# A change to a kernel

A Trainium2 kernel in raw Bass. Each change is traced through the code before it is run; then its result is given, and at the end why.

## The inputs

From the reference program:

~~~python
kernel_name = 'mk_audio_tower_d1_tok_audfeat256_r4_a49ae5'
~~~

The reference program's inputs, by name, type and shape:

~~~text
x: float32 [32, 4, 250]
L0_tok_W1: float32 [64, 4]
L0_tok_b1: float32 [64]
L0_tok_W2: float32 [64, 64]
L0_tok_b2: float32 [64]
L0_tok_W3: float32 [64, 4]
L0_tok_b3: float32 [64]
L0_tok_W4: float32 [64, 64]
L0_tok_b4: float32 [64]
L0_attn_e: float32 [4, 512, 64]
L0_attn_p: float32 [512, 64]
L0_attn_ln_scale: float32 [64]
L0_attn_W_q: float32 [8, 64, 64]
L0_attn_W_k: float32 [8, 64, 64]
L0_attn_W_v: float32 [8, 64, 64]
L0_attn_W_o: float32 [64, 512]
L0_attn_gamma: float32 [1, 8, 1, 1]
L0_ffn_gate_w: float32 [64, 16]
L0_ffn_gate_b: float32 [16]
L0_ffn_w1: float32 [16, 64, 128]
L0_ffn_b1: float32 [16, 128]
L0_ffn_w2: float32 [16, 128, 64]
L0_ffn_b2: float32 [16, 64]
L0_ffn_gamma: float32 [64]
L0_ffn_beta: float32 [64]
~~~

## The kernel

This version passes the check below. Parts that the changes do not touch are left out, as marked.

~~~python
from contextlib import ExitStack
import numpy as np
import concourse.bass as bass
from concourse import mybir
ALU = mybir.AluOpType
ACT = mybir.ActivationFunctionType
AX = mybir.AxisListType
F32 = mybir.dt.float32
F32R = mybir.dt.float32r
BF16 = mybir.dt.bfloat16
ds = bass.ds
B, D_IN, L = 32, 4, 250
D = 64
H = 8
E = 16
F = 128
G = 16
R = 128 // E
STEPS = 8
T = L // 2
PAIRS = B // 2
C = 2 * L
CH = 4
NCHUNK = PAIRS * CH
LANES = 4
ROUNDS = 2
LP = PAIRS // (ROUNDS * LANES)
EPS = 1e-5
BIG = 3.0e38
PARTS = 3
XROWS = PARTS * PARTS * D_IN
AROWS = XROWS + PARTS
HALF = 64
XK = HALF + AROWS
ONES2 = 1.0019378662109375
Q_ROW, ONE_ROW, K_ROW, S_ROWS = 64, 80, 96, 112
C_IDENT = 0
C_W1, C_W2, C_MS1, C_MS2 = 128, 129, 130, 131
C_IND = 132
C_II = C_IND + H
C_COLS = C_II + D
def constants():
# ... lines 43 to 53 left out
    c[:, C_II:C_II + D] = np.tile(np.eye(D), (2, 1))
# ... lines 55 to 58 left out
def build(nc, cst, xin, xparts, acws, w24, wqT, wkT, wvT, woT, wq, wk, gam, lns,
          gw, gb, w1, b1, w2, b2, fg, fb, out):
    with ExitStack() as ctx:
        def sb(name, shape, dt=F32):
            return ctx.enter_context(nc.sbuf_tensor(name, shape, dt))
        def sem(name):
            return ctx.enter_context(nc.semaphore(name))
        def f32(ap):
            return ap.bitcast(F32)
        bank = [ctx.enter_context(nc.psum_tensor(f"bank{i}", [128, 512], F32)) for i in range(8)]
# ... lines 69 to 106 left out
        def phase(*tensors):
            with ExitStack() as scope:
                return [[scope.enter_context(nc.sbuf_tensor(f"{name}{j}", shape, dt)) for j in range(n)]
                        for name, n, shape, dt in tensors]
        (x_in,), (x_res,), (x_part,), (wqv_sb,), (wko_sb,), (wraw,), (b1m,), (b2p,), (awt,), (awr,), (xa,), st_a, st_b, sh0, sh1, \
            miu, (xw,) = phase(
            ("x_in", 1, [128, 2, L], F32), ("x_res", 1, [128, 2, L], F32), ("x_part", 1, [128, 2, PARTS, L], BF16),
            ("wqv_sb", 1, [128, H, D], F32), ("wko_sb", 1, [128, H, 64], F32),
            ("wraw", 1, [128, 4, H * D], F32), ("b1m", 1, [128, G], F32), ("b2p", 1, [128, G, D], F32),
            ("awt", 1, [XK, 3, 2, D], F32), ("awr", 1, [XK, 2, 2, D], BF16),
# ... lines 117 to 159 left out
        def full(t):
            return t[tuple(slice(None) for _ in t.shape)]
        def gate_count(p, n):
            first = min(n, 13) + max(0, n - 16)
            return n if p == 0 else GATE + (p - 1) * (GATE - 3) + first
        def wait(eng, s, value):
            if not (isinstance(value, int) and value <= 0):
                eng.wait_ge(s, value)
        W_LOADS = [(wqv_sb[0:64, :, :], wqT), (wko_sb[0:64, :, :], wkT),
                   (wqv_sb[64:128, :, :], wvT), (wko_sb[64:128, :, :], woT)]
        S_LOADS = [(c_sb, cst), (acws_sb, acws)]
        A_LOADS = [(w24_sb, w24), (gam_sb, gam)]
        B_LOADS = [(wraw[:, 0, :], wq), (wraw[:, 1, :], wk), (lns_sb, lns), (gw_sb, gw), (gb_sb, gb),
                   (w1_sb, w1), (b1_sb, b1), (w2_sb, w2), (b2raw, b2), (fg_sb, fg), (fb_sb, fb)]
        def steps(step, first):
            for p in range(first, PAIRS + 2):
                step(p, p % 2, 0 <= p - 2, 0 <= p - 1 < PAIRS, p < PAIRS, p + 1 < PAIRS)
        def first_step(p):
            return p == 1
        def lane_step(t):
            return t % LANES, t // LANES
        def units_at(t):
            return [(k, s) for k, (at, s) in enumerate(FIRST_UNITS) if at == t]
        def lane_out(j):
            return bank[2 * j + 1][0:T, :].rearrange("p (c a d) -> p a c d", c=CH, a=2)
        def tokens_a(j, i):
            return h_all[:, 2 * LANES * CH * i:2 * LANES * CH * (i + 1), :]\
                .rearrange("p (a k c) d -> p a k c d", a=2, k=LANES)[:, :, j, :, :]
        def is_g(k):
            return k >= 8 and k % 2 == 0
        def unit_bank(k):
            return bank[2 + UNIT_BANKS[UNIT_ORDER.index(k)]]
        def ev_count(p, k):
            return 16 * p + (k if p == 0 else UNIT_ORDER.index(k)) + 1
        def units(v):
            return UNIT_ORDER[slice(0, 0) if v == 0 else slice(3 * (v - 1), 3 * v) if v < 3 else slice(2 * v, 2 * v + 2)]
        def valid(q):
            return 0 <= q < PAIRS
        def wait_read(eng, q, g):
            n_act = sum(k <= g for k in ACT_GROUPS)
            if g in ACT_GROUPS:
                wait(eng, c_relu, len(ACT_GROUPS) * q + n_act)
            else:
                wait(eng, c_gated, (G - len(ACT_GROUPS)) * q + g + 1 - n_act)
        def wait_gated(eng, q, g):
            if g in ACT_GROUPS:
                wait(eng, c_gatep, len(ACT_GROUPS) * q + sum(k <= g for k in ACT_GROUPS))
            else:
                wait_read(eng, q, g)
        def up_bank(g):
            return bank[4 + g % 4]
        def replicate(eng, dst, half, rev, p0, n, s, d0):
            cols = slice(p0 * C, (p0 + n) * C)
            src = xparts[rev, :, :].rearrange("p (d c) -> (p d) c", d=D_IN)[:, cols]
            eng.dma_start(dst[half:half + XROWS, d0 * C:(d0 + n) * C],
                          src.unsqueeze(1).to_broadcast([PARTS * D_IN, PARTS, n * C])).then_inc(s, 16)
        def replicas(eng, i, halves):
            for half in halves:
                replicate(eng, xa, half, 1 if half else 0, 2 * LANES * i, 2 * LANES, a_xa[i], 2 * LANES * i)
            for half in halves:
                replicate(eng, xw, half, 0 if half else 1, 2 * LANES * i + LANES, LANES, a_xw[i], LANES * i)
        def wait_scratch(eng):
            eng.wait_ge(a_scr, 16 * PARTS)
            eng.wait_ge(s_prepg, PREP_GX)
            eng.wait_ge(a_ones, 1)
        def spread_count(p):
            return 32 + 64 * p
        def wait_spread(eng, p, u):
            if u >= 2:
                eng.wait_ge(b_dup[u - 2], spread_count(p))
            elif p > 1:
                eng.wait_ge(b_dup[u + 2], spread_count(p - 1))
        def wait_low(eng, p, u):
            if u >= 2:
                eng.wait_ge(b_low[u - 2], 32 * p)
            elif p > 1:
                eng.wait_ge(b_low[u + 2], 32 * (p - 1))
# ... lines 237 to 250 left out
            def spread(p, j, u):
                sp.wait_ge(b_ev, ev_count(p, 8 + 2 * u))
                wait(sp, b_sc, 16 * (p - 1))
                for a in range(2):
                    for rows in (slice(0, 64), slice(64, 128)):
                        sp.dma_start(f32(m1[j][rows, 2 * u + a, :]), f32(mtop[u % 2][64 * a:64 * a + 64, :]))\
                            .then_inc(b_dup[u], 16)
                sp.wait_ge(b_gl, 4 * p + u + 1)
                for a in range(2):
                    sp.dma_start(f32(m2[j][0:64, 2 * u + a, :]), f32(mlow[u % 2][64 * a:64 * a + 64, :]))\
                        .then_inc(b_low[u], 16)
            def duplicate(p, j, u):
                if p > 0:
                    spread(p, j, u)
                    return
                sp.wait_ge(b_ev, 16 * p + 9 + 2 * u)
                for a in range(2):
                    sp.dma_start(f32(m1[j][64 - 64 * a:128 - 64 * a, 2 * u + a, :]),
                                 f32(m1[j][64 * a:64 * a + 64, 2 * u + a, :])).then_inc(b_dup[u], 16)
            def step_b(p, j, old2, old, new, ln):
                if new:
                    duplicate(p, j, 0)
                    duplicate(p, j, 1)
                    sp.wait_ge(b_s2, p + 1)
                    wait(sp, b_sc, 16 * (p - 1))
                    for k in range(2):
                        sp.dma_start(f32(m2[j][ONE_ROW + k:ONE_ROW + k + 1, :, :]),
                                     f32(s2[j][Q_ROW + k * H:Q_ROW + (k + 1) * H, :])).then_inc(b_row, 16)
                    duplicate(p, j, 2)
                    duplicate(p, j, 3)
# ... lines 281 to 293 left out
            def done(ins):
                count[0] += 1
                ins.then_inc(s_prepg, 1)
                gp.wait_ge(s_prepg, count[0])
# ... lines 298 to 341 left out
            def wide(t):
                return t.unsqueeze(2).to_broadcast([T, CH, D])
            def centred(p, s_out):
                gp.tensor_tensor(hc[:, :, :], h_all[:, ds(p * CH, CH), :], wide(aggr[:, :, 0]), ALU.subtract)\
                    .then_inc(s_out, 1)
# ... lines 347 to 363 left out
            def b_tokens(p):
                gp.wait_ge(b_inv, 7 * p + 7)
                centred(p, b_hc)
                gp.wait_ge(b_hc, p + 1)
                gp.tensor_tensor(z[:, :, :], hc[:, :, :], wide(inv[:, 6, :]), ALU.mult).then_inc(b_z, 1)
                gp.wait_ge(b_z, p + 1)
                wait(gp, b_xt, p)
                gp.tensor_tensor(xn[:, :, :, :], z[:, :, :].unsqueeze(2).to_broadcast([T, CH, 2, D]),
                                 lns4, ALU.mult).then_inc(b_xn, 1)
# ... lines 373 to 416 left out
            def gate_group(q, g):
                n = len(ACT_GROUPS) * q + ACT_GROUPS.index(g)
                gp.wait_ge(c_relu, n + 1)
                gp.wait_ge(c_wbs, q + 1)
                wait(gp, c_dn, 8 * q + g // 2 - 3)
                gp.tensor_tensor(gated[g % 8][:, :], relu_sb[n % 3][:, :], wb[q % 2][:, :], ALU.mult).then_inc(c_gatep, 1)
            def c_total(q):
                gp.wait_ge(c_yl, q + 1)
                gp.wait_ge(c_yh, q + 1)
                wait(gp, c_f, q)
                gp.tensor_tensor(y_moe[:, :], y_low[:, :], y_high[:, :], ALU.add).then_inc(c_y, 1)
# ... lines 428 to 470 left out
            def evac(j, i, k):
                act.wait_ge(a_mm[j], i * STEPS + k + 1)
                ps = bank[2 * j][:, 0:C].rearrange("p (b l) -> p b l", b=2)
                if k < STEPS - 1:
                    act.activation(st_a[j][:, :, 1:L + 1], ps, ACT.Relu).then_inc(a_sa[j], 1)
                else:
                    wait(act, a_c[j], i)
                    act.activation(sh0[j][0:64, :, 1:L], ps[0:64, :, 0:L - 1], ACT.Relu)
                    act.activation(sh1[j][64:128, :, 0:L - 1], ps[64:128, :, L - 2::-1], ACT.Relu)\
                        .then_inc(a_sa[j], 1)
# ... lines 481 to 493 left out
            def round_b(p, j):
                act.wait_ge(b_xt, p + 1)
                wait(act, b_s1, p)
                act.activation(rnd1[:, :], bank[0][:, 0:C], ACT.Copy).then_inc(b_rnd, 1)
                wait(act, b_sc, 16 * (p - 1))
                act.activation(s2[j][0:64, :], bank[0][0:64, 0:C], ACT.Copy).then_inc(b_rnd, 1)
            def round_rows(p):
                act.wait_ge(b_qt, p + 1)
                wait(act, b_s2, p)
                act.activation(rnd2[64:S_ROWS, :], bank[0][64:S_ROWS, 0:C], ACT.Copy).then_inc(b_rnd2, 1)
# ... lines 504 to 522 left out
            def first_pair(t):
                if t == FIRST_TOKENS:
                    act.wait_ge(s_prepg, PREP_G)
                    act.wait_ge(b_xt, 1)
                    act.activation(rnd1[:, :], bank[0][:, 0:C], ACT.Copy).then_inc(b_rnd, 1)
                    act.wait_ge(b_rnd, 1)
                    act.activation(s2[0][0:64, :], f32(rnd1[0:64, :]), ACT.Copy).then_inc(b_rnd, 1)
                for k, s in units_at(t):
                    unit(0, 0, k, bank[2 * lane_step(s)[0]])
                if t == FIRST_ROWS:
                    round_rows(0)
# ... lines 534 to 537 left out
            def evac_y(p, b):
                act.wait_ge(b_pv, 8 * p + 4 * b + 4)
                wait(act, b_f, p)
                act.activation(y_att[b][:, :], bank[1][:, 0:L], ACT.Copy).then_inc(b_y, 1)
            def step_b(p, j, old2, old, new, ln):
                def exps(v, c):
                    n = 2 * v + c
                    n += 16 * (p - 1)
                    act.wait_ge(b_sc, n + 1)
                    wait(act, b_pv, 8 * (p - 1) + v + 1 - PROBS)
                    act.activation(prob[(8 * (p - 1) + v) % PROBS][:, :, c, :], bank[5 + n % 3][0:T, 0:C].rearrange("p (h l) -> p h l", h=2),
                                   ACT.Exp).then_inc(b_exp, 1)
# ... lines 550 to 582 left out
            def step_b_tail(p, j, old2, old, new, ln):
                if p == PAIRS + 1:
                    evac_y(p - 2, 1)
                else:
                    step_b(p, j, old2, old, new, ln)
            def tokens_c(q):
                act.wait_ge(c_xt, q + 1)
                if q < 2:
                    act.wait_ge(b_dup[q + 2], spread_count(PAIRS - 1))
                act.activation(cs1[q % 3][:, :], bank[2][:, 0:C], ACT.Copy).then_inc(c_s1, 1)
            def normed(q):
                act.wait_ge(c_inv, 3 * q + 3)
                wait(act, c_xt, q)
                wait(act, c_half, q - 3)
                for c in range(CH):
                    last = act.activation(cxn[q % 4][:, c, :, :], h_all[:, q * CH + c, :].unsqueeze(1).to_broadcast([T, 2, D]),
                                          ACT.Identity, bias=cnb[:, 0, c:c + 1], scale=cinv[:, 0, c:c + 1])
                last.then_inc(c_hn, 1)
            def result(q):
                act.wait_ge(c_inv, 3 * (q + 4) + 3)
                wait(act, c_gres, 2 * q - 1)
                for c in range(CH):
                    last = act.activation(yz[:, 0, c, :], yt[:, c, :], ACT.Identity, bias=cnb[:, 1, c:c + 1],
                                          scale=cinv[:, 1, c:c + 1])
                last.then_inc(c_yz, 1)
            def gate_weights(p):
                act.wait_ge(c_gate, gate_count(p, GATE_D))
                if p == 0:
                    act.activation(top[:, 7, :], top[:, 6, :], ACT.Exp).then_inc(c_e, 1)
                else:
                    act.activation(top[:, 9, :], top[:, 6, :], ACT.Sigmoid, scale=-1.0)
                    act.activation(top[:, 10, :], top[:, 6, :], ACT.Sigmoid).then_inc(c_e, 1)
            def token_weights(p):
                act.wait_ge(c_wt, p + 1)
                wait(act, c_gated, (G - len(ACT_GROUPS)) * (p - 1))
                wait(act, c_gatep, len(ACT_GROUPS) * (p - 1))
                act.activation(wb[p % 2][:, :], bank[3][:, 0:C], ACT.Copy).then_inc(c_wbs, 1)
            def slot_c(p, v):
                q = p - 1
                if v == 3 and valid(p - 2):
                    act.wait_ge(c_dn, 8 * (p - 2) + 8)
                    wait(act, c_y, p - 2)
                    act.activation(y_low[:, :], bank[0][:, 0:C], ACT.Copy).then_inc(c_yl, 1)
                    if p - 2 < PAIRS - 1:
                        act.activation(y_high[:, :], bank[1][:, 0:C], ACT.Copy).then_inc(c_yh, 1)
                if v == 4 and valid(p):
                    gate_weights(p)
                for g in (2 * v, 2 * v + 1):
                    if valid(q) and g in ACT_GROUPS:
                        n = len(ACT_GROUPS) * q + ACT_GROUPS.index(g)
                        act.wait_ge(c_up, 8 * q + v + 1)
                        wait(act, c_gatep, n - 2)
                        act.activation(relu_sb[n % 3][:, :], up_bank(g)[:, 0:C], ACT.Relu, bias=b1_sb[:, g:g + 1])\
                            .then_inc(c_relu, 1)
                if v == 1 and valid(p + 1):
                    normed(p + 1)
                if v == 5 and 0 <= p - 3 < PAIRS - 1:
                    result(p - 3)
                if v == 3 and valid(p + 1):
                    tokens_c(p + 1)
                if v == 6 and valid(p):
                    token_weights(p)
# ... lines 645 to 649 left out
        def _(dve):
            count = [0]
            def done(ins):
                count[0] += 1
                ins.then_inc(s_prep, 1)
                dve.wait_ge(s_prep, count[0])
# ... lines 656 to 675 left out
            def weights():
                dve.wait_ge(ld_a, 16 * len(A_LOADS))
                dve.tensor_scalar(g2[:, :], gam_sb[:, :], 2.0, None, ALU.mult)
                dve.tensor_scalar(gneg[:, :], gam_sb[:, :], -1.0, None, ALU.mult)
                done(dve.tensor_scalar(cap_lo[:, :], gam_sb[:, :], 0.0, None, ALU.is_lt))
                done(dve.tensor_scalar(cap_hi[:, :], cap_lo[:, :], BIG, 1.0, ALU.mult, ALU.add))
                dve.wait_ge(s_wprod, 1)
                dve.tensor_tensor(wraw[:, 2, :].rearrange("p (h d) -> p h d", h=H),
                                  bank[6][:, :].rearrange("p (h d) -> p h d", h=H),
                                  g2[:, :].unsqueeze(2).to_broadcast([128, H, D]), ALU.mult)
                done(dve.tensor_copy(wraw[:, 3, :], bank[7][:, :]))
                assert count[0] == PREP_W
            def evac(j, i, k):
                dve.wait_ge(a_mm[j], i * STEPS + k + 1)
                ps = bank[2 * j + 1][:, 0:C].rearrange("p (b l) -> p b l", b=2)
                if k < STEPS - 1:
                    dve.tensor_scalar(st_b[j][:, :, 1:L + 1], ps, 0.0, None, ALU.max).then_inc(a_sb[j], 1)
                else:
                    wait(dve, a_c[j], i)
                    dve.tensor_scalar(sh1[j][0:64, :, 1:L], ps[0:64, :, 0:L - 1], 0.0, None, ALU.max)
                    dve.tensor_scalar(sh0[j][64:128, :, 0:L - 1], ps[64:128, :, L - 2::-1], 0.0, None, ALU.max)\
                        .then_inc(a_sb[j], 1)
# ... lines 698 to 710 left out
            def norm(p, s_ln):
                norm_stats(p, s_ln)
                norm_aggr(p, s_ln)
            def norm_stats(p, s_ln):
                for c in range(CH):
                    last = dve.bn_stats(stats[:, c, :], h_all[:, ds(p * CH + c, 1), :])
                last.then_inc(s_ln, 1)
            def norm_aggr(p, s_ln):
                dve.wait_ge(s_ln, 2 * p + 1)
                wait(dve, b_xn if s_ln is b_ln else c_hn, p)
                dve.memset(spare[:, :], 0.0)
                for c in range(CH):
                    last = dve.bn_aggr(aggr[:, c, :], stats[:, c, :])
                last.then_inc(s_ln, 1)
            def stack_b(p, j):
                dve.wait_ge(b_rnd, 2 * p + (2 if p else 1))
                wait(dve, b_sc, 16 * (p - 1))
                dve.scalar_tensor_tensor(s1[j][:, :], f32(rnd1[:, :]), c_sb[:, C_MS1:C_MS1 + 1],
                                         bank[0][:, 0:C], ALU.mult, ALU.add).then_inc(b_s1, 1)
            def stack_rows(p, j):
                dve.wait_ge(b_rnd2, p + 1)
                dve.scalar_tensor_tensor(s2[j][64:S_ROWS, :], f32(rnd2[64:S_ROWS, :]),
                                         c_sb[64:S_ROWS, C_MS2:C_MS2 + 1], bank[0][64:S_ROWS, 0:C],
                                         ALU.mult, ALU.add).then_inc(b_s2, 1)
            def square_sum(p, n):
                if n == 0:
                    wait(dve, b_qkw, 2 * p)
                dve.wait_ge(b_sum, 8 * p + n + 1)
                dve.tensor_reduce(qk[:, n // 2, n % 2, :], sq2[n % 2][:, :, :], AX.X, ALU.add).then_inc(b_red, 1)
            def low_part(p, j, k, src):
                dve.wait_ge(b_ev, ev_count(p, k))
                if p > 0:
                    u = (k - 8) // 2
                    wait_low(dve, p, u)
                    dve.tensor_tensor(mlow[u % 2][:, :], src[:, 0:C], f32(mtop[u % 2][:, :]), ALU.subtract)\
                        .then_inc(b_gl, 1)
                    return
                for a in range(2):
                    rows, h = slice(64 * a, 64 * a + 64), k - 8 + a
                    last = dve.tensor_tensor(m2[j][0:64, h, :], src[rows, 0:C], f32(m1[j][rows, h, :]), ALU.subtract)
                last.then_inc(b_gl, 1)
# ... lines 752 to 775 left out
            def residual(p, k):
                rows = h_all[:, ds(p * CH, CH), :]
                part = bank[0][0:T, :].rearrange("p (c a d) -> p c a d", c=CH, a=2)[:, :, k, :]
                if k == 0:
                    dve.wait_ge(b_f, p + 1)
                    dve.tensor_tensor(z2[:, :, :], part, rows, ALU.add).then_inc(b_half, 1)
                else:
                    dve.wait_ge(b_half, p + 1)
                    dve.tensor_tensor(rows, part, z2[:, :, :], ALU.add).then_inc(b_res, 1)
            def step_b(p, j, old2, old, new, ln):
                def caps(v, hh):
                    h = (2 * v + hh) % H
                    dve.wait_ge(b_exp, 16 * (p - 1) + 2 * v + 2)
                    part = prob[(8 * (p - 1) + v) % PROBS][:, hh, :, :]
                    dve.tensor_scalar(part, part, cap_hi[0:T, h:h + 1], cap_lo[0:T, h:h + 1], ALU.min, ALU.max)\
                        .then_inc(b_cap, 1)
                def unit(k):
                    if 2 <= k < 8:
                        square_sum(p, k - 2)
                    if is_g(k):
                        low_part(p, j, k, unit_bank(k))
                if p == PAIRS - 1:
                    wait(dve, b_xn, PAIRS)
                    c_stats(0)
                    c_aggr(0)
                if ln:
                    norm_stats(p + 1, b_ln)
                    norm_aggr(p + 1, b_ln)
                for v in range(8):
                    if new and v == 0 and not first_step(p):
                        stack_b(p, j)
                    rest = list(units(v)) if new else []
                    for c in range(2):
                        if old2 and v == 3 and c == 0:
                            residual(p - 2, 1)
                        if rest and v < 7:
                            unit(rest.pop(0))
                        if old:
                            caps(v, c)
                    for k in rest:
                        unit(k)
                    if v == 2 and old2:
                        residual(p - 2, 0)
                    if new and v == 4:
                        square_sum(p, 6)
                        square_sum(p, 7)
                        stack_rows(p, j)
                    if p == PAIRS:
                        start_c(v)
            def start_c(v):
                if v >= 2:
                    for g in (2 * v - 4, 2 * v - 3):
                        group_c(0, g)
            def c_stats(q):
                for c in range(CH):
                    last = dve.bn_stats(stats[:, c, :], h_all[:, q * CH + c, :])
                last.then_inc(c_ln, 1)
            def c_aggr(q):
                dve.wait_ge(c_ln, 2 * q + 1)
                wait(dve, c_inv, 3 * q)
                for c in range(CH):
                    last = dve.bn_aggr(cagg[:, 0, c, :], stats[:, c, :])
                last.then_inc(c_ln, 1)
            def step_b_tail(p, j, old2, old, new, ln):
                if p == PAIRS + 1:
                    pass
                else:
                    step_b(p, j, old2, old, new, ln)
            def gate_step(p, n):
                def done(ins):
                    ins.then_inc(c_gate, 1)
                def wide(t):
                    return t.unsqueeze(2).to_broadcast([T, CH, E])
                dsc = desc[:, :].unsqueeze(1).to_broadcast([T, CH, E])
                if n == 0:
                    dve.wait_ge(c_lg, p + 1)
                else:
                    dve.wait_ge(c_gate, gate_count(p, n - 1 if n == GATE_D else n))
                if n == 0:
                    parts = bank[3][0:T, 0:CH * E].rearrange("p (c e) -> p c e", c=CH)
                    done(dve.tensor_tensor(lg[:, 0, :, :], parts, gb_sb[:, :].unsqueeze(1).to_broadcast([T, CH, E]),
                                           ALU.add))
                k, src = (0, lg[:, 0, :, :]) if n < 7 else (1, lg[:, 3, :, :])
                if n in (1, 7):
                    done(dve.tensor_reduce(top[:, 2 * k, :], src, AX.X, ALU.max))
                if n in (2, 9):
                    done(dve.tensor_tensor(lg[:, 1, :, :], src, wide(top[:, 2 * k, :]), ALU.is_equal))
                if n in (3, 10):
                    done(dve.tensor_tensor(lg[:, 5, :, :], lg[:, 1, :, :], dsc, ALU.mult))
                if n in (4, 11):
                    done(dve.tensor_reduce(top[:, 2 * k + 1, :], lg[:, 5, :, :], AX.X, ALU.max))
                if n in (5, 12):
                    done(dve.tensor_tensor(lg[:, 2 + 2 * k, :, :], lg[:, 5, :, :], wide(top[:, 2 * k + 1, :]),
                                           ALU.is_equal))
                if n == 6:
                    done(dve.scalar_tensor_tensor(lg[:, 3, :, :], lg[:, 2, :, :], -BIG, lg[:, 0, :, :],
                                                  ALU.mult, ALU.add))
                if n == 8:
                    done(dve.tensor_tensor(top[:, 6, :], top[:, 2, :], top[:, 0, :], ALU.subtract))
                if n == (13 if p == 0 else 16):
                    dve.wait_ge(c_e, p + 1)
                if n == 13:
                    done(dve.tensor_scalar(top[:, 8, :], top[:, 7, :], 1.0, None, ALU.add))
                if n == 14:
                    done(dve.reciprocal(top[:, 9, :], top[:, 8, :]))
                if n == 15:
                    done(dve.tensor_tensor(top[:, 10, :], top[:, 9, :], top[:, 7, :], ALU.mult))
                if n == 16:
                    dve.tensor_tensor(lg[:, 5, :, :], lg[:, 2, :, :], wide(top[:, 9, :]), ALU.mult)
                    done(dve.tensor_tensor(lg[:, 6, :, :], lg[:, 4, :, :], wide(top[:, 10, :]), ALU.mult))
                if n == 17:
                    wait(dve, c_wt, p)
                    first, second = (lg[:, k, :, :].unsqueeze(3).to_broadcast([T, CH, E, R]) for k in (5, 6))
                    done(dve.tensor_tensor(wtok[:, :, :, :], first, second, ALU.add))
            def fused(q, g):
                dve.wait_ge(c_up, 8 * q + g // 2 + 1)
                dve.wait_ge(c_wbs, q + 1)
                wait(dve, c_dn, 8 * q + g // 2 - 3)
                dve.scalar_tensor_tensor(gated[g % 8][:, :], up_bank(g)[:, 0:C], nb1[:, g:g + 1], wb[q % 2][:, :],
                                         ALU.max, ALU.mult).then_inc(c_gated, 1)
            def with_input(q, k):
                part = bank[2][0:T, :].rearrange("p (c a d) -> p c a d", c=CH, a=2)[:, :, k, :]
                if k == 0:
                    dve.wait_ge(c_f, q + 1)
                    dve.wait_ge(c_hn, q + 1)
                    dve.tensor_tensor(yh[:, :, :], part, cxn[q % 4][:, :, 0, :], ALU.add).then_inc(c_half, 1)
                else:
                    dve.wait_ge(c_half, q + 1)
                    wait(dve, c_yz, q)
                    dve.tensor_tensor(yt[:, :, :], part, yh[:, :, :], ALU.add).then_inc(c_yt, 1)
            def result(q):
                dve.wait_ge(c_yt, q + 1)
                wait(dve, c_inv, 3 * (q + 4))
                for c in range(CH):
                    last = dve.bn_stats(stats2[:, c, :], yt[:, c, :])
                last.then_inc(c_fin, 1)
                dve.wait_ge(c_fin, 2 * q + 1)
                for c in range(CH):
                    last = dve.bn_aggr(cagg[:, 1, c, :], stats2[:, c, :])
                last.then_inc(c_fin, 1)
            def last_sum(q):
                dve.wait_ge(c_yl, q + 1)
                dve.wait_ge(c_dn, 8 * q + 8)
                dve.wait_ge(c_f, q)
                dve.tensor_tensor(y_moe[:, :], bank[1][:, 0:C], y_low[:, :], ALU.add).then_inc(c_y, 1)
            def last_result(q):
                dve.wait_ge(c_fin, 2 * q + 2)
                for c in range(CH):
                    last = dve.scalar_tensor_tensor(y_fg[:, c, :], yt[:, c, :], cagg[:, 1, c, 0:1], fg_sb[:, :],
                                                    ALU.subtract, ALU.mult)
                last.then_inc(c_yfg, 1)
                dve.wait_ge(c_yfg, 1)
                dve.wait_ge(c_hfb, 1)
                dve.wait_ge(c_inv, 3 * (q + 4) + 2)
                for c in range(CH):
                    last = dve.scalar_tensor_tensor(res_last[:, c, :], y_fg[:, c, :], cinv[:, 1, c:c + 1], h_fb[:, c, :],
                                                    ALU.mult, ALU.add)
                last.then_inc(c_last, 1)
            GATE_AT_0 = {2: (0,), 3: (1, 2, 3), 4: (4, 5, 6), 5: (7, 8, 9), 6: (10, 11), 7: (12, 13, 14), 8: (15, 16),
                         9: (17,)}
            GATE_AT = {2: (0,), 3: (1, 2, 3), 4: (4, 5, 6), 5: (7, 8, 9), 6: (10, 11), 7: (12, 16), 8: (17,)}
            def group_c(p, g):
                if valid(p - 1) and g not in ACT_GROUPS:
                    fused(p - 1, g)
                if p == 0 and g == 0:
                    c_stats(1)
                if p == 0 and g == 1:
                    c_aggr(1)
                if valid(p + 2) and g == 12:
                    c_stats(p + 2)
                if valid(p + 2) and g == 13:
                    c_aggr(p + 2)
                if p == 1 and g in (3, 4):
                    residual(PAIRS - 1, g - 3)
                if valid(p):
                    for n in (GATE_AT_0 if p == 0 else GATE_AT).get(g, ()):
                        gate_step(p, n)
                if p - 2 == PAIRS - 1 and g == 13:
                    last_sum(p - 2)
                if valid(p - 2) and g in (14, 15):
                    with_input(p - 2, g - 14)
                if valid(p - 2) and g == 15:
                    result(p - 2)
                if p - 2 == PAIRS - 1 and g == 15:
                    last_result(p - 2)
            steps(step_b_tail, 1)
            for g in range(12, 16):
                group_c(0, g)
            for p in range(1, PAIRS + 2):
                for g in range(16):
                    group_c(p, g)
        @block.tensor
        def _(pe):
            pe.wait_ge(ld_w, 16 * len(W_LOADS))
            for h in range(H):
                for cols in (slice(0, 64), slice(64, 128)):
                    for rows, dst in ((slice(0, 64), bank[6]), (slice(64, 128), bank[7])):
                        last = pe.matmul(dst[cols, h * D:(h + 1) * D], wqv_sb[rows, h, :], wko_sb[rows, h, :],
                                         start=True, stop=True)
            last.then_inc(s_wprod, 1)
            pe.wait_ge(s_prep, PREP_A)
            pe.wait_ge(s_prepg, PREP_GA)
            pe.wait_ge(ld_a, 16 * len(A_LOADS))
            def xterms(j, i, k):
                p0 = (2 * i * LANES + j) * C
                p1, q = p0 + LANES * C, (i * LANES + j) * C
                lo, hi = slice(0, AROWS), slice(HALF, XK)
                a, b = bank[2 * j], bank[2 * j + 1]
                x1 = xw[:, q:q + C] if k % 2 else xa[:, p1:p1 + C]
                pe.matmul(a[0:64, 0:C], acw[lo, 0, :], xa[lo, p0:p0 + C], start=True, stop=k == 0)
                pe.matmul(b[64:128, 0:C], acw[hi, 0, :], xa[hi, p0:p0 + C], start=True, stop=k == 0)
                pe.matmul(a[64:128, 0:C], acw[lo, 0, :], x1[lo, :], start=True, stop=k == 0)
                return pe.matmul(b[0:64, 0:C], acw[hi, 0, :], x1[hi, :], start=True, stop=k == 0)
            def states(j):
                lo, hi = slice(0, 64), slice(64, 128)
                for src, cols in ((st_a[j], lo), (st_b[j], hi)):
                    for rows, dst in ((lo, bank[2 * j]), (hi, bank[2 * j + 1])):
                        last = pe.matmul(dst[cols, 0:C].rearrange("p (b l) -> p b l", b=2), w24_sb[rows, 0, :],
                                         src[rows, :, 0:L], start=False, stop=True)
                return last
            def bank_free(j, i, k):
                held = (k - 1) * LANES + j
                if i == ROUNDS - 1 and held == FIRST_TOKENS - 1:
                    pe.wait_ge(b_s1, 1)
                if i == ROUNDS - 1 and held == FIRST_ROWS - 1:
                    pe.wait_ge(b_s2, 1)
                for n, (t, s) in enumerate(FIRST_UNITS):
                    if i == ROUNDS - 1 and s == held:
                        if is_g(n):
                            pe.wait_ge(b_gl, (n - 8) // 2 + 1)
                        else:
                            pe.wait_ge(b_ev, n + 1)
            def step_a(j, i, k):
                bank_free(j, i, k)
                if k == 0:
                    if i == 0 and j == LANES - 1:
                        pe.wait_ge(s_prep, PREP_W)
                    wait(pe, a_miu[j], i)
                    wait(pe, a_h[j], i)
                    pe.wait_ge(a_xa[i], 32)
                    xterms(j, i, k).then_inc(a_mm[j], 1)
                else:
                    pe.wait_ge(a_sa[j], i * STEPS + k)
                    pe.wait_ge(a_sb[j], i * STEPS + k)
                    if k == 1:
                        pe.wait_ge(a_xw[i], 32)
                    xterms(j, i, k)
                    states(j).then_inc(a_mm[j], 1)
            def outputs(j, i):
                p0 = (2 * i * LANES + j) * C
                dst = bank[2 * j]
                bank_free(j, i, STEPS)
                pe.wait_ge(a_sa[j], i * STEPS + STEPS)
                pe.wait_ge(a_sb[j], i * STEPS + STEPS)
                for h, sh in ((0, sh0[j]), (1, sh1[j])):
                    pe.matmul(dst[64 * h:64 * h + 64, 0:C].rearrange("p (b l) -> p b l", b=2), w24_sb[:, 1, :],
                              sh[:, :, :], start=True, stop=False)
                for h in range(2):
                    x = xa[0:XK, p0 + h * LANES * C:p0 + h * LANES * C + C]
                    last = pe.matmul(dst[64 * h:64 * h + 64, 0:C], acw[:, 1, :], x, start=False, stop=True)
                last.then_inc(a_c[j], 1)
            def body_a(i):
                for k in range(STEPS):
                    for j in range(LANES):
                        step_a(j, i, k)
                        if i == ROUNDS - 1:
                            first_pair(k * LANES + j)
                for j in range(LANES):
                    outputs(j, i)
                for j in range(LANES):
                    pe.wait_ge(a_miu[j], i + 1)
                    for c in range(CH):
                        last = pe.transpose(bank[2 * j + 1][0:T, c * 128:(c + 1) * 128], miu[j][:, c * T:(c + 1) * T],
                                            ident)
                    last.then_inc(a_t[j], 1)
                    if i == ROUNDS - 1 and j == 0:
                        tokens_b(1)
            def tokens_b(p):
                pe.wait_ge(b_xn, p + 1)
                wait(pe, b_s2, p)
                for c in range(CH):
                    last = pe.transpose(bank[0][:, c * T:(c + 1) * T],
                                        xn[:, c, :, :].rearrange("p a d -> p (a d)"), ident[0:T, 0:T])
                last.then_inc(b_xt, 1)
            def rows_b(p):
                pe.wait_ge(b_qkw, 2 * p + 2)
                wait(pe, b_res, p - 1)
                for c in range(CH):
                    last = pe.transpose(bank[0][0:S_ROWS, c * T:(c + 1) * T], qkw[:, c, :], ident[0:T, 0:T])
                last.then_inc(b_qt, 1)
            def project(j, k, dst):
                c, q = (k // 2, k % 2) if k < 8 else ((k - 8) // 2, 2)
                for hi_lo, first in ((0, True), (1, False)):
                    if not is_g(k):
                        w = (wqku_hi, wqku_lo)[hi_lo]
                        last = pe.matmul(dst[0:T, :], s1[j][:, c * T:(c + 1) * T], w[:, q, :],
                                         start=first, stop=not first)
                    else:
                        w = (wg_hi, wg_lo)[hi_lo]
                        last = pe.matmul(dst[:, 0:C], w[:, (k - 8) * 64:(k - 6) * 64],
                                         s1[j][:, :], start=first, stop=not first)
                last.then_inc(b_pj, 1)
            def first_pair(t):
                def emptied(s):
                    lane, step = lane_step(s)
                    pe.wait_ge(a_sa[lane], (ROUNDS - 1) * STEPS + step + 1)
                    return lane
                if t == FIRST_TOKENS:
                    emptied(t - 1)
                    pe.wait_ge(s_prepg, PREP_G)
                    tokens_b(0)
                if t == FIRST_ROWS:
                    emptied(t - 1)
                    rows_b(0)
                for k, s in units_at(t):
                    if k == 0:
                        pe.wait_ge(b_s1, 1)
                    project(0, k, bank[2 * emptied(s)])
            for i in range(ROUNDS):
                body_a(i)
            def products(p, v, jj, hh):
                b = v // 4
                pe.wait_ge(b_cap, 16 * p + 2 * v + hh + 1)
                if hh == 0:
                    if v == 0:
                        pe.wait_ge(b_ev, 16 * (p + 1))
                    if v % 4 == 0:
                        wait(pe, b_y, 2 * p + b)
                h = (2 * v + hh) % H
                for c in range(2):
                    last = pe.matmul(bank[1][64 * c:64 * c + 64, 0:L], u_sb[jj][:, 2 * b + c, h * D:(h + 1) * D],
                                     prob[(8 * p + v) % PROBS][:, hh, c, :], start=h == 0, stop=h == H - 1)
                if hh == 1:
                    last.then_inc(b_pv, 1)
            def fold_b(p):
                pe.wait_ge(b_y, 2 * p + 2)
                for c in range(CH):
                    last = pe.transpose(bank[0][0:T, c * 128:(c + 1) * 128],
                                        y_att[c // 2][:, (c % 2) * T:(c % 2 + 1) * T], ident)
                last.then_inc(b_f, 1)
            def step_b(p, j, old2, old, new, ln):
                o = 1 - j
                def scores(v, c):
                    b, hp, n = v // 4, v % 4, 16 * (p - 1) + 2 * v + c
                    wait(pe, b_exp, n - 2)
                    if v < 4 and c == 0:
                        pe.wait_ge(b_dup[hp], spread_count(p - 1))
                        if p == 1:
                            pe.wait_ge(b_gl, hp + 1)
                        else:
                            pe.wait_ge(b_low[hp], 32 * (p - 1))
                    cols = slice((2 * b + c) * T, (2 * b + c + 1) * T)
                    ps = bank[5 + n % 3][0:T, 0:C].rearrange("p (h l) -> p h l", h=2)
                    pe.matmul(ps, s1[o][:, cols], m1[o][:, 2 * hp:2 * hp + 2, b * L:(b + 1) * L],
                              start=True, stop=False)
                    pe.matmul(ps, s2[o][:, cols], m2[o][:, 2 * hp:2 * hp + 2, b * L:(b + 1) * L],
                              start=False, stop=True).then_inc(b_sc, 1)
                def unit(k):
                    held = [n for n in UNIT_ORDER[:UNIT_ORDER.index(k)] if unit_bank(n) is unit_bank(k)]
                    if not held:
                        wait(pe, b_ev, 16 * p)
                        wait(pe, b_gl, 4 * p)
                    elif is_g(held[-1]):
                        pe.wait_ge(b_gl, 4 * p + (held[-1] - 8) // 2 + 1)
                    else:
                        pe.wait_ge(b_ev, ev_count(p, held[-1]))
                    if k == UNIT_ORDER[0]:
                        pe.wait_ge(b_s1, p + 1)
                    project(j, k, unit_bank(k))
                if first_step(p):
                    for n in range(LANES):
                        pe.wait_ge(a_h[n], ROUNDS)
                for v in range(8):
                    if new and v == 0 and not first_step(p):
                        tokens_b(p)
                    if old and v == 0:
                        pe.wait_ge(b_row, 32 * p)
                    rest = list(units(v)) if new else []
                    for c in range(2):
                        if old:
                            scores(v, c)
                        if v == 1 and c == 0 and old2:
                            for n in range(4, 8):
                                for hh in range(2):
                                    products(p - 2, n, j, hh)
                        if rest:
                            unit(rest.pop(0))
                        if new and v == 5 and c == 0:
                            rows_b(p)
                    for k in rest:
                        unit(k)
                    if v == 6 and p == PAIRS:
                        for n in (4, 5):
                            for hh in range(2):
                                products(p - 1, n, o, hh)
                    if v == 4 and old:
                        for n in range(4):
                            for hh in range(2):
                                products(p - 1, n, o, hh)
                    if old2 and v == 1:
                        if new:
                            pe.wait_ge(b_s1, p + 1)
                        fold_b(p - 2)
                    if p == PAIRS:
                        start_c(v)
            def start_c(v):
                if v == 1:
                    pe.wait_ge(b_ev, 16 * PAIRS)
                    pe.wait_ge(b_gl, 4 * PAIRS)
                    tokens_c(0)
                if v == 2:
                    logits(0)
                if v == 6:
                    tokens_c(1)
                if v == 7:
                    weights_c(0)
            def step_b_tail(p, j, old2, old, new, ln):
                if p == PAIRS + 1:
                    for n in (6, 7):
                        for hh in range(2):
                            products(p - 2, n, j, hh)
                else:
                    step_b(p, j, old2, old, new, ln)
            LO, HI = slice(0, 64), slice(64, 128)
            def up(q, v):
                if v == 0:
                    pe.wait_ge(c_s1, q + 1)
                for g in (2 * v, 2 * v + 1):
                    wait_read(pe, *((q, g - 4) if g >= 4 else (q - 1, g + 12)))
                for cols in (LO, HI):
                    for g, rows in ((2 * v, LO), (2 * v + 1, HI)):
                        last = pe.matmul(up_bank(g)[cols, 0:C], w1_sb[rows, g, cols], cs1[q % 3][rows, :],
                                         start=True, stop=True)
                last.then_inc(c_up, 1)
            def extra(q):
                pe.wait_ge(c_wbs, q + 1)
                for cols, part in ((LO, slice(0, L)), (HI, slice(L, C))):
                    for rows, y in ((LO, bank[0]), (HI, bank[1])):
                        pe.matmul(y[cols, part], b2f[rows, :], wb[q % 2][rows, part], start=False, stop=False,
                                  skip_group_check=True)
            def down(q, v):
                if v == 0 and q == 0:
                    pe.wait_ge(b_res, PAIRS)
                for g in (2 * v, 2 * v + 1):
                    wait_gated(pe, q, g)
                for rows, y, copied in ((LO, bank[0], c_yl), (HI, bank[1], c_yh)):
                    if v == 0:
                        wait(pe, copied, q)
                    for g, cols in ((2 * v, LO), (2 * v + 1, HI)):
                        last = pe.matmul(y[cols, 0:C], w2_sb[rows, g, :], gated[g % 8][rows, :],
                                         start=v == 0, stop=v == 7, skip_group_check=True)
                last.then_inc(c_dn, 1)
            def logits(p):
                pe.wait_ge(c_s1, p + 1)
                wait(pe, c_wbs, p)
                for c in range(CH):
                    for lo, hi in ((0, 64), (64, T)):
                        last = pe.matmul(bank[3][lo:hi, c * E:(c + 1) * E], cs1[p % 3][LO, c * T + lo:c * T + hi],
                                         gw_sb[:, :], start=True, stop=True)
                last.then_inc(c_lg, 1)
            def tokens_c(q):
                pe.wait_ge(c_hn, q + 1)
                wait(pe, c_yt, q - 3)
                for c in range(CH):
                    last = pe.transpose(bank[2][:, c * T:(c + 1) * T],
                                        cxn[q % 4][:, c, :, :].rearrange("p a d -> p (a d)"), ident[0:T, 0:T])
                last.then_inc(c_xt, 1)
            def weights_c(p):
                pe.wait_ge(c_gate, gate_count(p, GATE))
                wait(pe, c_wbs, p)
                for c in range(CH):
                    last = pe.transpose(bank[3][:, c * T:(c + 1) * T],
                                        wtok[:, c, :, :].rearrange("p e r -> p (e r)"), ident[0:T, 0:T])
                last.then_inc(c_wt, 1)
            def fold_c(q):
                pe.wait_ge(c_y, q + 1)
                pe.wait_ge(c_s1, min(q + 4, PAIRS))
                for c in range(CH):
                    last = pe.transpose(bank[2][0:T, c * 128:(c + 1) * 128], y_moe[:, c * T:(c + 1) * T], ident)
                last.then_inc(c_f, 1)
            def slot_c(p, v):
                if valid(p - 1):
                    up(p - 1, v)
                if p == 1 and v == 1:
                    fold_b(PAIRS - 1)
                if v == 0 and valid(p):
                    logits(p)
                if v == 3:
                    if valid(p + 1):
                        tokens_c(p + 1)
                if v == 6:
                    if valid(p):
                        weights_c(p)
                    if valid(p - 2):
                        fold_c(p - 2)
                if v < 3 and valid(p - 2):
                    down(p - 2, v + 5)
                if v >= 3 and valid(p - 1):
                    down(p - 1, v - 3)
                if v == 3 and valid(p - 1):
                    extra(p - 1)
            steps(step_b_tail, 1)
            for p in range(1, PAIRS + 2):
                for v in range(8):
                    slot_c(p, v)
SPLIT = (1, 3, 4)
FIRST_NORM, FIRST_TOKENS, FIRST_ROWS, SECOND_NORM = 0, 9, 21, 17
FIRST_UNITS = ((11, 9), (11, 10), (13, 11), (13, 12), (15, 13), (15, 14), (17, 15), (17, 16),
               (18, 17), (19, 18), (20, 19), (22, 21), (23, 22), (24, 23), (25, 24), (26, 25))
UNIT_ORDER = (8, 0, 1, 2, 10, 3, 4, 5, 6, 7, 9, 12, 11, 14, 13, 15)
UNIT_BANKS = (0, 1, 2, 1, 0, 2, 1, 2, 0, 1, 2, 0, 1, 2, 1, 0)
PREP_A = 5
PREP_W = 8
PREP_GX = 1
PREP_GA = PREP_GX + 6 * LANES
PREP_G = PREP_GA + 36
GATE_D = 9
PROBS = 6
ACT_GROUPS = (1, 4, 6, 9, 12, 14)
GATE = 18
def kernel(**inputs):
    import concourse.bacc as bacc
    from concourse.bass_utils import run_bass_kernel_spmd
    def a(name):
        return np.asarray(inputs[name])
    def rows(x, n):
        return np.broadcast_to(x[None], (n,) + x.shape)
    def stacked(w, bias, halves):
        o = np.zeros((128, D), np.float32)
        for r in range(halves):
            if w is not None:
                o[r * HALF:r * HALF + XROWS] = np.tile(np.repeat(w.T, PARTS, axis=0), (PARTS, 1))
            o[r * HALF + XROWS:r * HALF + AROWS] = bias
        return o
    x = a("x").transpose(1, 0, 2).reshape(D_IN * B, L)
    W2T, W4T = a("L0_tok_W2").T, a("L0_tok_W4").T
    w_q, w_k, w_v = a("L0_attn_W_q"), a("L0_attn_W_k"), a("L0_attn_W_v")
    qT, kT, vT = (w.transpose(2, 0, 1) for w in (w_q, w_k, w_v))
    oT = a("L0_attn_W_o").reshape(D, H, D).transpose(2, 1, 0)
    w1 = a("L0_ffn_w1").reshape(E, D, G, R)
    arrays = {
        "cst": constants(),
        "xin": np.stack([x, x[:, ::-1]], axis=1),
        "acws": np.stack([stacked(a("L0_tok_W1"), a("L0_tok_b1"), 2), stacked(None, a("L0_tok_b2"), 2),
                          stacked(a("L0_tok_W3"), a("L0_tok_b3"), 1), stacked(None, a("L0_tok_b4"), 1)], axis=1),
        "w24": np.stack([np.tile(W2T, (2, 1)), np.tile(W4T, (2, 1))], axis=1),
        "wqT": qT,
        "wkT": kT,
        "wvT": vT,
        "woT": oT,
        "wq": np.tile(w_q.transpose(1, 0, 2).reshape(D, H * D), (2, 1)),
        "wk": np.tile(w_k.transpose(1, 0, 2).reshape(D, H * D), (2, 1)),
        "gam": rows(a("L0_attn_gamma").reshape(H), 128),
        "lns": rows(a("L0_attn_ln_scale"), T),
        "gw": a("L0_ffn_gate_w"),
        "gb": rows(a("L0_ffn_gate_b"), T),
        "w1": np.tile(w1.transpose(1, 2, 0, 3).reshape(D, G, 128), (2, 1, 1)),
        "b1": a("L0_ffn_b1").reshape(E, G, R).transpose(0, 2, 1).reshape(128, G),
        "w2": a("L0_ffn_w2").reshape(E, G, R, D).transpose(0, 2, 1, 3).reshape(128, G, D),
        "b2": np.repeat(a("L0_ffn_b2"), R, axis=0),
        "fg": rows(a("L0_ffn_gamma"), T),
        "fb": rows(a("L0_ffn_beta"), T),
    }
    nc = bacc.Bacc("TRN2", target_bir_lowering=False, num_devices=1)
    ins, args = {}, {}
    for name, v in arrays.items():
        v = np.ascontiguousarray(v)
        ins[f"in_{name}"] = v
        args[name] = nc.dram_tensor(f"in_{name}", v.shape, mybir.dt.from_np(v.dtype), kind="ExternalInput").ap()
    out = nc.dram_tensor("out", (B, L, D), F32, kind="ExternalOutput").ap()
    xparts = nc.dram_tensor("xparts", (2, PARTS, D_IN * B * L), BF16, kind="Internal").ap()
    build(nc, **args, xparts=xparts, out=out)
    r = run_bass_kernel_spmd(nc, [ins], core_ids=[0])
    return r.results[0]["out"]
~~~

## The check

Each version is built for the chip and then run in the instruction-level simulator with its race detector on. The run must end, and the outputs must be finite and agree with the reference within bounds. A version can fail by a data race, a semaphore race, a deadlock, NaN or inf, wrong values, a read of memory that it has not written, or a refusal by the build. The simulator fills memory that was never written with NaN and refuses most reads of bytes that still belong to an earlier tile.

## Change 1, to the kernel above

~~~diff
--- before.py
+++ after.py
@@ -973,6 +973,9 @@
                         last = pe.matmul(dst[cols, h * D:(h + 1) * D], wqv_sb[rows, h, :], wko_sb[rows, h, :],
                                          start=True, stop=True)
             last.then_inc(s_wprod, 1)
+            for n in range(WARM):
+                pe.matmul(bank[5][0:64, :], wqv_sb[0:64, 0, :], wko_sb[0:64, :, :].rearrange("p h d -> p (h d)"),
+                          start=True, stop=True)
             pe.wait_ge(s_prep, PREP_A)
             pe.wait_ge(s_prepg, PREP_GA)
             pe.wait_ge(ld_a, 16 * len(A_LOADS))
@@ -1279,6 +1282,7 @@
                 for v in range(8):
                     slot_c(p, v)
 SPLIT = (1, 3, 4)
+WARM = 5
 FIRST_NORM, FIRST_TOKENS, FIRST_ROWS, SECOND_NORM = 0, 9, 21, 17
 FIRST_UNITS = ((11, 9), (11, 10), (13, 11), (13, 12), (15, 13), (15, 14), (17, 15), (17, 16),
                (18, 17), (19, 18), (20, 19), (22, 21), (23, 22), (24, 23), (25, 24), (26, 25))
~~~

### Trace

1. The hunks.
   - Hunk 1, on the tensor queue after `last.then_inc(s_wprod, 1)` and before `pe.wait_ge(s_prep, PREP_A)`: a loop of `WARM` matmuls into `bank[5][0:64, :]`. It reads `wqv_sb[0:64, 0, :]` and all of `wko_sb[0:64, :, :]`. It has no wait and no increment.
   - Hunk 2: module name `WARM = 5`.

2. Name and operands. `build` reads `WARM` when called, after the module body has run, as it does `PREP_A`, so the name exists. `wqv_sb` is `[128, H, D]` F32, so the stationary slice is 64 partitions by 64 columns. `wko_sb` is `[128, H, 64]` F32 with `H = 8`. Its last two dims are contiguous, so "p h d -> p (h d)" gives 64 by 512. K is 64 on both, both start at partition 0, and the output is 64 by 512. At four bytes that is 2048 bytes, exactly one bank. The Trainium skill's PSUM page sets one bank per matmul output as the limit, which is met. Both dtypes are F32, the pair already multiplied in the product loop.

3. Who writes the operand bytes first? `W_LOADS` fills `wqv_sb[0:64]`, `wko_sb[0:64]` and the upper halves by four DMAs. The queue begins with `pe.wait_ge(ld_w, 16 * len(W_LOADS))`, which is 64, the full count of all four. Head 0 of `wqv_sb` and heads 0 to 7 of `wko_sb` are therefore landed. The reads meet no NaN from unwritten bytes.

4. Does bank 5 hold anything live at that moment? The product loop writes only banks 6 and 7, for h = 0 and h = 7 alike. DVE reads those in `weights()` after `s_wprod`, and the new loop touches neither. The first printed use of bank 5 is lane 2, `b = bank[2 * j + 1]`, in `xterms(2, 0, 0)`, on the same queue and later. Its reader, DVE `evac(2, 0, 0)`, waits for `a_mm[2] >= 1`. That increment is on a matmul issued after all five warm ones, and matmuls complete in program order. No printed reader meets a warm write.

5. Do the warm writes spoil accumulation state? They set the written bits of quadrants 0 and 1 over 512 columns. Then `b[64:128, 0:C]` and `b[0:64, 0:C]` are issued with `start=True`, covering quadrants 2, 3 and 0, 1. Each clears the whole bank in its quadrants before overwriting. At k = 1 the order is again start, then `states` with `start=False` over columns 0 to 499, written just before. At k = 7 the same holds. Columns 500 to 511 keep warm data until the lane transposes write `c * 128:(c + 1) * 128` up to 512. `lane_out(2)` reads rows 0 to T only after those transposes. No warm value reaches an output.

6. Row tiles. The last product matmul is rows 64:128 into bank 7, the warm ones are rows 0:64 into bank 5: different banks. Five warm matmuls share one row tile and one bank, with starts in order. Lane 2's upper-row matmuls into bank 5 follow eight matmuls of lanes 0 and 1 plus waits on `s_prep` and `s_prepg`, so completion in order separates them.

7. Semaphores. `s_wprod` still fires once, at the last product, and DVE's `wait_ge(s_wprod, 1)` is unchanged. Nothing waits on the warm loop. It adds no wait, so no cycle can form.

8. Reuse of the operand memory is the sharper question. `phase` closes its scope, so later phases may lie over `wqv_sb` and `wko_sb`, and the warm reads are not covered by `s_wprod`. Which writers come first? `rnd1` and `s2[0]` are written by ACT after `b_xt >= 1`, a later tensor instruction. `s1[0]` follows `b_rnd`; the projections' evacuations follow later matmuls. `hc`, `z` and `xn` in `b_tokens(0)` need `b_inv`, whose source rows in `h_all` come through lane transposes. All these follow the warm reads. `wraw[:, 2, :]` and `wraw[:, 3, :]`, written straight after `s_wprod`, are in the same phase as the operands, hence disjoint.

9. The later phase lists and part of the preparation code of GpSimd, DVE and ACT are left out. A preparation write there into overlaid bytes, ordered only by `s_wprod` or `PREP_W`, would race with the new reads. No printed line shows one.

10. Weighing. Shapes, bank use, written bits and semaphores close. The riskiest new access is the late read of `wqv_sb` and `wko_sb`; among printed writers it is closed by `act.wait_ge(b_xt, 1)` and the later tensor increments. The forecast is a pass, with a data race on overlaid operand memory as the remaining doubt.

Verdict before the run: it passes the check (chance of passing: 83 in 100).

### Result

The version failed with a data race.

~~~text
PsumBankConflict: PSUM bank conflict (core 0): PE WRITE(bank5) and the earlier PE WRITE(bank5) both use PSUM bank 5, partitions 0-31, and nothing orders them: the earlier instruction is PE instruction #37 and engine PE is only synchronized with PE instructions through #0. PSUM collision: two Tensor Engine matmuls from different row tiles (stationary operands at SBUF partitions 0 and 64, tiling mode 64x64) write the same PSUM bank quadrant (partitions 0-63 and 0-63) without ordering. The PE array runs different row tiles of one tiling mode concurrently; on trn2 this is NRT error 1004 (PSUM_COLLISION) at 4 or more fp32 columns per matmul and silently wrong sums at 1-2 columns.
Prior Instruction I-8154 :  PE Matmult out=[dt.float32@bank5_set:[[512, 64], [1, 512]]] in=[dt.float32@wko_sb0_set:[[512, 64], [1, 512]], dt.float32@wqv_sb0_set:[[512, 64], [1, 64]]] start_tensor_calc=True stop_tensor_calc=True tile_size=(64, 64) tile_position=(0, 0) 
Current Instruction I-8172 :  PE Matmult out=[dt.float32@bank5_set:[[512, 64], [1, 500]]] in=[dt.bfloat16@xa0_set+515000:[[8000, 39], [1, 500]], dt.bfloat16@acw_set+8192:[[128, 39], [1, 64]]] start_tensor_calc=True stop_tensor_calc=True tile_size=(64, 64) tile_position=(64, 0)  update:S[a_mm2]++1
~~~

## Trying a fix

The message names two TensorE writes of bank 5, partitions 0-63, from row tiles 0 and 64. The earlier one, out `[512, 64], [1, 512]` with `wko_sb0` and `wqv_sb0` at `tile_position=(0, 0)`, is a matmul of the warm loop. The current one, updating `a_mm2`, is the last of `xterms(2, 0, 0)`: `b[0:64, 0:C]` from `acw[hi, 0, :]`, at `(64, 0)`. Step 6 named this pair, but took intervening matmuls and waits on preparation for ordering; none waits for a warm matmul to complete. The added line with `bank[5][0:64, :]` set it off. A repair can give the bank one row tile until a wait covers the warm write. Bank 4 does: `xterms` and `states` write it only from `lo`. Moving the output needs neither a wait nor other operands.

~~~diff
--- before.py
+++ after.py
@@ -975,5 +975,5 @@
             last.then_inc(s_wprod, 1)
             for n in range(WARM):
-                pe.matmul(bank[5][0:64, :], wqv_sb[0:64, 0, :], wko_sb[0:64, :, :].rearrange("p h d -> p (h d)"),
+                pe.matmul(bank[4][0:64, :], wqv_sb[0:64, 0, :], wko_sb[0:64, :, :].rearrange("p h d -> p (h d)"),
                           start=True, stop=True)
             pe.wait_ge(s_prep, PREP_A)
~~~

Lane 2 first writes `bank[4]` through `a[0:64, 0:C]` from `lo`, the warm loop's row tile, with `start=True`, so queue order suffices. ACT reads it only after `a_mm[2]`. The full-height matmuls of `outputs` come after waits on `a_sa[2]` and `a_sb[2]`. No semaphore count or space total changes. What remains is a hidden use of bank 4 in left-out code, or a race on operand memory that later phases may overlay. A pass is likely. Chance of passing: 88 in 100.

The patched version passed the check.

The run confirms that one row tile in the target bank removes the refusal; the patched version was not run on a chip. The patch cures the fault without added order and gives up nothing: all five matmuls remain, with their operands and their place in the queue. No other printed place needs mending. The pass shows no race over reused operand memory in the simulator.

## Why change 1 failed

The deciding rule is on the Trainium skill's PSUM page: different row tiles may not write one bank and quadrant at the same time, and software must synchronise them. Queue order does not. Before the change, lane 2's own `hi` matmuls were the first printed writes to bank 5, so there was no earlier row tile to meet.

The hazard exists on the chip, with error 1004 at these widths. Eleven matmuls and several waits lie between the pair; whether they would really overlap was not run.

The trace in hindsight. Step 6 went wrong. It reached the right pair of places and closed with "so completion in order separates them". In-order start and completion was taken as an ordering between row tiles. The printed waits on `s_prep` and `s_prepg` come with no increment from a warm matmul.

The printed code showed it: `hi` is `slice(HALF, XK)` with `HALF = 64`, the warm operands start at row 0, both outputs cover partitions 0 to 63 of bank 5, and no `then_inc` stands in the loop. Step 6's remark that products and warm matmuls use different banks was right. Step 4 settles only readers, so it could not close this write pair. Step 10 repeats the error of step 6 when it counts bank use among the points that close and calls the operand reads the riskiest new access.

The doubt in steps 8 to 10 about overlaid operand memory is not the reported fault. The patched version keeps the same reads and was not refused, which settles nothing about the chip.

To carry over. When matmuls are added that write a PSUM bank, compare the stationary operand's start partition with that of the matmuls before and after them into the same bank and quadrants. If the row tiles differ and the tiling mode is the same, look for a wait or an explicit drain that covers the earlier matmul's completion, because queue order does not count.
